# A change to a kernel

A Trainium2 kernel in raw Bass. Each change is traced through the code before it is run; then its result is given, and at the end why.

## The inputs

From the reference program:

~~~python
kernel_name = 'mk_sandwich_d2_jaxref_r8_893c63'
~~~

The reference program's inputs, by name, type and shape:

~~~text
L0_attn_x: float32 [4, 512, 256]
L0_attn_A_log: float32 [256, 16]
L0_attn_D: float32 [256]
L0_attn_W_xproj: float32 [96, 256]
L0_attn_W_dt: float32 [256, 64]
L0_attn_b_dt: float32 [256]
L0_ffn_gamma: float32 [256]
L0_ffn_beta: float32 [256]
L0_ffn_weight: float32 [256, 256]
L0_ffn_bias: float32 [256]
L0_ffn_alpha: float32 [256]
L1_attn_W_delta: float32 [256, 128]
L1_attn_W_dt: float32 [128, 256]
L1_attn_b_dt: float32 [256]
L1_attn_W_B: float32 [256, 16]
L1_attn_W_C: float32 [256, 16]
L1_attn_A_log: float32 [256, 16]
L1_attn_D: float32 [256]
L1_ffn_gate_w: float32 [16, 256]
L1_ffn_w1: float32 [16, 176, 256]
L1_ffn_w2: float32 [16, 256, 176]
L1_ffn_w3: float32 [16, 176, 256]
L1_ffn_sw1: float32 [352, 256]
L1_ffn_sw2: float32 [256, 352]
L1_ffn_sw3: float32 [352, 256]
~~~

## The kernel

This version passes the check below. Parts that the changes do not touch are left out, as marked.

~~~python
import concourse.bass as bass
from concourse import mybir
from contextlib import ExitStack
F32 = mybir.dt.float32
BF16 = mybir.dt.bfloat16
U32 = mybir.dt.uint32
ALU = mybir.AluOpType
ACT = mybir.ActivationFunctionType
AX = mybir.AxisListType
P = 128
D = 256
H = D // P
BATCH, SEQ = 4, 512
T = BATCH * SEQ
C = T // P
CQ = 4
Q = C // CQ
N = 16
RANK = (64, 128)
E = 16
ES = 18
INTER = 176
IR = INTER - P
SR = 2 * INTER - 2 * P
EPS = 1e-5
UNITS = N * H
STEPS = BATCH * N
STATE_RING, ABAR_RING, CREP_RING, V_RING, B_RING = 8, 4, 4, 4, 4
TILES = 2 * T // P + E - 1
# ... lines 30 to 39 stand in the diff
            return ctx.enter_context(nc.sbuf_tensor(name, shape, dt))
        def sem(name):
            return ctx.enter_context(nc.semaphore(name))
        X = sb("residual", [P, C, D])
        tok_a = sb("tok_a", [P, C, D])
        feat_a = sb("feat_a", [P, H, T])
        arena = sb("arena", [P, 3 * H * T // 1])
        dtT = arena[:, 0:H * T].rearrange("p (h t) -> p h t", h=H)
# ... lines 48 to 54 stand in the diff
        rings = sb("rings", [P, ring_end + 2 * T])
        crep = rings[:, 0:CREP_RING * SEQ].rearrange("p (r t) -> p r t", r=CREP_RING)
        abar = rings[:, CREP_RING * SEQ:(CREP_RING + ABAR_RING) * SEQ].rearrange("p (r t) -> p r t", r=ABAR_RING)
        bcT = rings[0:2 * N, ring_end:ring_end + T]
        v_ring = rings[:, ring_end:ring_end + V_RING * CQ * D].rearrange("p (r c d) -> p r c d", r=V_RING, c=CQ)
        dtpT = rings[:, ring_end + T:ring_end + 2 * T]
        f_moe = rings[:, 0:C * D].rearrange("p (c d) -> p c d", c=C)
        tile_x = rings[:, C * D:C * D + LOADS * D].rearrange("p (r d) -> p r d", r=LOADS)
        tile_y = rings[:, C * D + LOADS * D:C * D + 2 * LOADS * D].rearrange("p (r d) -> p r d", r=LOADS)
# ... lines 64 to 72 left out
        wdt_sb = [sb(f"wdt_sb{l}", [RANK[l], D]) for l in range(2)]
        bdt_sb = [sb(f"bdt_sb{l}", [P, H]) for l in range(2)]
        gamma_sb, beta_sb, bias_sb, alpha_sb = (sb(f"{n}_sb", [P, H]) for n in ("gamma", "beta", "bias", "alpha"))
        fw_sb = sb("fw_sb", [P, H, D])
        fw_sign = sb("fw_sign", [P, H, D], BF16)
        fw_signT = sb("fw_signT", [P, H, D], BF16)
        gatew_sb = sb("gatew_sb", [P, H, E])
# ... lines 80 to 90 stand in the diff
            size = 1
            for n in shape:
                size *= n
            view = route[:, cut[0]:cut[0] + size]
            cut[0] += size
            return view.rearrange("p (a b) -> p a b", a=shape[0])
        onehot = [part(C, E), part(C, E)]
        picked = part(C, E)
        chunk_count, chunk_end = part(E, C), part(E, C)
        more_rows = part(E, E)
# ... lines 101 to 106 stand in the diff
        tile_ef = sb("tile_ef", [P, TILES])
        tile_e = sb("tile_e", [P, TILES], U32)
        y_k = [tok_a, w13_sb[:, 0].rearrange("p e i -> p (e i)")[:, 0:C * D].rearrange("p (c d) -> p c d", c=C)]
        st6 = sb("st6", [P, C, 6])
        mom = sb("mom", [P, C, 2])
        std = sb("std", [P, C])
        rstd, shift = sb("rstd", [P, C]), sb("shift", [P, C])
        eps_sb = sb("eps_sb", [P, 1])
        probs = sb("probs", [P, C, E])
        row = sb("row", [P, C])
        top8 = sb("top8", [P, C, 8])
        top8i = sb("top8i", [P, C, 8], U32)
# ... lines 119 to 125 stand in the diff
        a_signT = early[:, C * D:3 * C * D // 2].bitcast(BF16).rearrange("p (h t) -> p h t", h=H)
        w_buf = early[:, 2 * C * D:3 * C * D].rearrange("p (h t) -> p h t", h=H)
        bank = [ctx.enter_context(nc.psum_tensor(f"bank{i}", [P, 512], F32)) for i in range(8)]
        ysum = bank[4:6]
        ysum_of = [bank[4:6], bank[6:8]]
        work = bank[6:8]
        logits = [b[:, 0:CQ * E].rearrange("p (c e) -> p c e", c=CQ) for b in bank[2:2 + Q]]
        ld_ident, ld_ffn, ld_gate, ld_w13, ld_w2, stored = (
            sem(n) for n in ("ld_ident", "ld_ffn", "ld_gate", "ld_w13", "ld_w2", "stored"))
        ld_x = [sem(f"ld_x{q}") for q in range(Q)]
        ld_ssm = [sem(f"ld_ssm{l}") for l in range(2)]
        dve_done = sem("dve_done")
        var_ready, std_ready = sem("var_ready"), sem("std_ready")
        scale_ready = sem("scale_ready")
        norm_ready = sem("norm_ready")
        tr_ready, tr_copied = sem("tr_ready"), sem("tr_copied")
        ytr_ready, ytr_copied = sem("ytr_ready"), sem("ytr_copied")
        ftr_ready, ftr_copied = sem("ftr_ready"), sem("ftr_copied")
        y_normed, r_normed, m_normed, y_added, r_added = (
            sem(n) for n in ("y_normed", "r_normed", "m_normed", "y_added", "r_added"))
        g_normed = sem("g_normed")
        scaled, ftok_ready, ftok_copied = sem("scaled"), sem("ftok_ready"), sem("ftok_copied")
        proj_ready, proj_copied = sem("proj_ready"), sem("proj_copied")
        pre_ready, pre_used = sem("pre_ready"), sem("pre_used")
        exp_ready, w_ready, err_ready, ln_ready = (
            sem(n) for n in ("exp_ready", "w_ready", "err_ready", "ln_ready"))
        dt_ready, u_ready, u0_ready = sem("dt_ready"), sem("u_ready"), sem("u0_ready")
        a_exp_ready, a_ready = sem("a_exp_ready"), sem("a_ready")
        bc_copied, btok_ready, btok_copied = sem("bc_copied"), sem("btok_ready"), sem("btok_copied")
        utr_ready, utr_copied = sem("utr_ready"), sem("utr_copied")
        c_stored = [sem(f"c_stored{q}") for q in range(Q)]
        crep_loaded = [sem(f"crep_loaded{k}") for k in range(CREP_RING)]
        v_ready, v_dve_ready = sem("v_ready"), sem("v_dve_ready")
# ... lines 159 to 164 stand in the diff
        ffn_ready = sem("ffn_ready")
        gate_ready, sm_in, sm_out = sem("gate_ready"), sem("sm_in"), sem("sm_out")
        up_ready, silu_ready, gated_ready, gT_ready, gT_copied, moe_ready, moe_copied = (
            sem(n) for n in ("up_ready", "silu_ready", "gated_ready", "gT_ready", "gT_copied", "moe_ready", "moe_copied"))
        onehot_ready, prefix_ready, slots_ready, experts_ready = (
            sem(n) for n in ("onehot_ready", "prefix_ready", "slots_ready", "experts_ready"))
        zeros_ready, sorted_zeroed, sorted_ready = sem("zeros_ready"), sem("sorted_zeroed"), sem("sorted_ready")
        x_loaded = [sem(f"x_loaded{k}") for k in range(LOADS)]
        y_stored = [sem(f"y_stored{k}") for k in range(LOADS)]
# ... lines 174 to 187 stand in the diff
        def norm_of(name, l):
            return {"y_add": (f_tok[l - 1], f_tok[l - 1], y_normed), "f_norm": (tok_a, X, g_normed),
                    "r_add": (f_tok[0], f_tok[0], r_normed), "m_norm": (f_moe, f_moe, m_normed)}[name]
        block = ctx.enter_context(nc.Block())
        @block.sync
        def _(sp):
            for q in range(Q):
                g = slice(q * CQ, (q + 1) * CQ)
                sp.dma_start(X[:, g, :], x.rearrange("(c p) d -> p c d", p=P)[:, g, :]).then_inc(ld_x[q], 16)
                if q == 0:
                    sp.dma_start(ident[:, :], eye).then_inc(ld_ident, 16)
            for l in range(2):
                for dst, src in ((a_sb[l], a_log[l]), (dskip_sb[l], d_skip[l]), (bdt_sb[l], b_dt[l])):
                    view = src.rearrange("(h p) n -> p h n", p=P) if dst is a_sb[l] else src
                    sp.dma_start(dst[:], view).then_inc(ld_ssm[l], 16)
                sp.dma_start(win_sb[l][:, :, :], w_in[l].rearrange("(h p) r -> p h r", p=P)).then_inc(ld_ssm[l], 16)
                sp.dma_start(wdt_sb[l][:, :], w_dt[l]).then_inc(ld_ssm[l], 16)
            sp.dma_start(fw_sb[:, :, :], weight.rearrange("(h p) d -> p h d", p=P)).then_inc(ld_ffn, 16)
            for dst, src in ((gamma_sb, gamma), (beta_sb, beta), (bias_sb, bias), (alpha_sb, alpha)):
                sp.dma_start(dst[:, :], src).then_inc(ld_ffn, 16)
# ... lines 208 to 215 stand in the diff
                    sp.wait_ge(bc_copied, l * Q + q + 1)
                    sp.dma_start(c_rows[l][:, t], bcT[N:2 * N, t]).then_inc(c_stored[q], 16)
            def load_c(l, s):
                b, n = s // N, s % N
                if n == 0:
                    sp.wait_ge(c_stored[b], 16 * (l + 1))
                if s >= CREP_RING or l:
                    sp.wait_ge(hc_ready, l * BATCH * UNITS + H * (s + 1 - CREP_RING))
                sp.dma_start(crep[:, s % CREP_RING, :], c_rows[l][n, b * SEQ:(b + 1) * SEQ].partition_broadcast(P))\
                  .then_inc(crep_loaded[s % CREP_RING], 16)
            store_c(0)
            sp.wait_ge(zeros_ready, 1)
            for s in range(STEPS):
                load_c(0, s)
                lo, hi = s * TILES // STEPS, (s + 1) * TILES // STEPS
                if hi > lo:
                    sp.dma_start(x_tiles[lo:hi].rearrange("t p d -> (t p) d"), zeros[:, :]).then_inc(sorted_zeroed, 16)
            store_c(1)
            for s in range(STEPS):
                load_c(1, s)
                if s == 0:
                    sp.wait_ge(dt_ready, 2 * BATCH * H)
                if s % 2 == 0:
                    for e in range(s // 2 * ES // (STEPS // 2), (s // 2 + 1) * ES // (STEPS // 2)):
                        sp.dma_start(w13_sb[:, :, e, :], w13[e].rearrange("(h p) i -> p h i", p=P)).then_inc(ld_w13, 16)
            sp.wait_ge(ytr_copied, 2 * Q * H)
# ... lines 242 to 270 stand in the diff
            sp.wait_ge(stored, 16 * C // 2)
        @block.vector
        def _(dve):
            steps = [0]
            norms = [0]
            stat_of = {}
            def done(ins, times=1):
                steps[0] += times
                return ins.then_inc(dve_done, 1)
            def settle():
                dve.wait_ge(dve_done, steps[0])
            def stat(src, q, ready=None, count=0, each=1):
# ... lines 283 to 288 left out
                for c in range(q * CQ, (q + 1) * CQ):
                    ins = dve.bn_aggr(mom[:, c, :], st6[:, c, :])
                ins.then_inc(var_ready, 1)
# ... lines 292 to 306 left out
            def stage(name, q, l):
# ... lines 308 to 350 left out
                elif name == "g_stat":
# ... lines 352 to 356 left out
                    dve.tensor_tensor(mom[:, g, 1], mom[:, g, 1], rstd[:, g], ALU.mult).then_inc(var_ready, 1)
# ... lines 358 to 361 left out
                elif name == "f_mm":
                    for h in range(H):
                        dve.wait_ge(ffn_ready, q * H + h + 1)
                        dve.tensor_scalar(feat_a[:, h, t], bank[4 + h][:, :], bias_sb[:, h:h + 1], alpha_sb[:, h:h + 1],
                                          ALU.add, ALU.mult).then_inc(scaled, 1)
# ... lines 367 to 376 left out
                elif name == "pick":
# ... lines 378 to 382 left out
                    done(dve.tensor_tensor(probs[:, g, :], probs[:, g, :], row[:, g].unsqueeze(2).to_broadcast([P, CQ, E]),
                                           ALU.mult))
                    settle()
                    for c in range(q * CQ, (q + 1) * CQ):
                        done(dve.max(top8[:, c, :], probs[:, c, :]))
                    settle()
                    for c in range(q * CQ, (q + 1) * CQ):
                        done(dve.max_index(top8i[:, c, :], top8[:, c, :], probs[:, c, :]))
                    settle()
# ... lines 392 to 398 stand in the diff
                    settle()
                    dve.tensor_tensor(picked[:, g, :], onehot[0][:, g, :], onehot[1][:, g, :], ALU.add).then_inc(onehot_ready, 1)
            def ssm_weights(l):
                dve.wait_ge(ld_ssm[l], 80)
                dve.wait_ge(a_exp_ready, l + 1)
                dve.tensor_scalar(a_sb[l][:, :, :], a_sb[l][:, :, :], -1.0, None, ALU.mult).then_inc(a_ready, 1)
            def b_columns(l):
                dve.wait_ge(btok_ready, l + 1)
                dve.tensor_copy(b_tok[:, :, :], bank[0][:, :].rearrange("p (c k) -> p c k", c=C)[:, :, 0:N])\
# ... lines 408 to 415 left out
            def y_out(l, b):
                dve.wait_ge(state_free, l * BATCH * UNITS + (b + 1) * UNITS)
                for h in range(H):
                    t = slice(b * SEQ, (b + 1) * SEQ)
                    dve.scalar_tensor_tensor(yT[:, h, t], feat_a[:, h, t], dskip_sb[l][:, h:h + 1], ysum_of[b % 2][h][:, :],
                                             ALU.mult, ALU.add).then_inc(ysum_free, 1)
            def scan(l):
# ... lines 423 to 426 left out
                dve.wait_ge(utr_copied, (l + 1) * Q * 2)
                dve.wait_ge(btok_copied, l + 1)
                input_part(l, 0)
                for s in range(STEPS):
                    for h in range(H):
# ... lines 432 to 436 left out
                        dve.tensor_tensor_scan(state[:, u % STATE_RING, :], abar[:, u % ABAR_RING, :], bank[u % B_RING][:, :],
                                               0.0, ALU.mult, ALU.add).then_inc(h_ready, 1)
# ... lines 439 to 462 left out
            for h in range(H):
                ins = dve.tensor_scalar(fw_sb[:, h, :], fw_sb[:, h, :], mom[:, h, 0:1], None, ALU.subtract)
# ... lines 465 to 475 left out
            shared_done = [0]
            def shared_gates(n):
                for i in range(shared_done[0], shared_done[0] + n):
                    dve.wait_ge(silu_ready, i + 1)
                    c, g = i // 2, i % 2
                    dve.tensor_tensor(gated[:, c % 2, g * INTER:(g + 1) * INTER], silu[:, g, :], bank[g][:, INTER:2 * INTER],
                                      ALU.mult).then_inc(gated_ready, 1)
                shared_done[0] += n
# ... lines 484 to 507 left out
            for k in range(2):
                done(dve.tensor_tensor(slot_k, slot, onehot[k], ALU.mult))
                settle()
                done(dve.tensor_reduce(slot_f[:, k, :], slot_k, AX.X, ALU.add))
                settle()
                dve.tensor_copy(slot_u[k][:, :], slot_f[:, k, :]).then_inc(slots_ready, 1)
            shared_gates(2)
            done(dve.tensor_tensor(past_end, tile_end[:, :].unsqueeze(1).to_broadcast([P, TILES, E]),
                                   iota_tile.unsqueeze(2).to_broadcast([P, TILES, E]), ALU.is_le))
            settle()
# ... lines 518 to 523 stand in the diff
            def tile_gate(at, i):
                dve.wait_ge(tsilu_ready, at(i + 1))
                dve.tensor_tensor(gated[:, i % 2, 0:INTER], silu[:, i % 2, :], bank[i % 2][:, INTER:2 * INTER],
                                  ALU.mult).then_inc(tgated_ready, 1)
            def tile_out(at, i):
                if i >= LOADS:
                    dve.wait_ge(y_stored[i % LOADS], at.stored(i))
                dve.wait_ge(ty_ready, at(i + 1))
                dve.tensor_copy(tile_y[:, i % LOADS, :], ysum[i % 2][:, 0:D]).then_inc(ty_copied, 1)
# ... lines 533 to 541 left out
            tile_out(Tile(), TILES - 1)
            for name, q in combine:
                if name == "gates":
                    shared_gates(2 * (SHARED_FIRST + q) - shared_done[0])
                elif name == "m_add":
                    dve.wait_ge(moe_copied, (q + 1) * CQ)
                    for j in range(CQ + 1):
                        for k, c in ((0, q * CQ + j), (1, q * CQ + j - 1)):
# ... lines 550 to 556 stand in the diff
                                                          f_moe[:, c, :], ALU.mult, ALU.add))
                    settle()
                elif name == "m_stat":
                    stat(f_moe, q)
                elif name == "m_norm":
                    scale(name, q)
                else:
                    for c in range(q * CQ, (q + 1) * CQ, 2):
                        dve.wait_ge(m_normed, c + 2)
                        dve.tensor_tensor(X[:, c:c + 2, :], X[:, c:c + 2, :], f_moe[:, c:c + 2, :], ALU.add).then_inc(out_ready, 1)
        @block.scalar
        def _(act):
# ... lines 569 to 581 left out
            def stage(name, q, l):
# ... lines 583 to 589 left out
                elif name == "turn":
                    for h in range(H):
                        act.wait_ge(tr_ready, k * H + h + 1)
                        act.activation(feat_a[:, h, t], work[h][:, :], ACT.Copy).then_inc(tr_copied, 1)
                elif name == "proj":
                    act.wait_ge(proj_ready, 2 * k + 1)
                    act.activation(dtpT[0:RANK[l], t], bank[0][0:RANK[l], :], ACT.Copy).then_inc(proj_copied, 1)
                    act.wait_ge(proj_ready, 2 * k + 2)
                    act.activation(bcT[:, t], bank[1][0:2 * N, :], ACT.Copy).then_inc(bc_copied, 1)
# ... lines 599 to 641 left out
            def scan(l):
                base = l * BATCH * UNITS
                def input_part(s):
# ... lines 645 to 647 left out
                    for j in range(CQ - (s % 2 == 0)):
                        c = b * CQ + j
                        ins = act.activation(v_ring[:, s % V_RING, j, :], tok_a[:, c, :], ACT.Copy, scale=b_tok[:, c, n:n + 1])
# ... lines 651 to 663 left out
                act.wait_ge(utr_copied, (l + 1) * Q * 2)
# ... lines 665 to 684 left out
            def shared(lo, hi):
                for c in range(lo, hi + 2):
                    if c < hi:
                        for g in range(2):
                            act.wait_ge(up_ready, 2 * c + g + 1)
                            act.activation(silu[:, g, :], bank[g][:, 0:INTER], ACT.Silu).then_inc(silu_ready, 1)
                    if lo <= c - 1 < hi:
                        k = (c - 1) % 2
                        act.wait_ge(gT_ready, c)
                        act.activation(gatedT[:, k, 0:2, :], bank[2 + k][:, 0:2 * P].rearrange("p (a b) -> p a b", a=2), ACT.Copy)
                        act.activation(gatedT[0:SR, k, 2, :], bank[2 + k][0:SR, 2 * P:3 * P], ACT.Copy).then_inc(gT_copied, 1)
                    if c - 2 >= lo:
                        act.wait_ge(moe_ready, c - 1)
# ... lines 698 to 704 stand in the diff
                    act.activation(silu[:, (i + 1) % 2, :], bank[(i + 1) % 2][:, 0:INTER], ACT.Silu).then_inc(tsilu_ready, 1)
# ... lines 706 to 711 stand in the diff
            for name, q in combine:
                stage(name, q, 2)
        @block.gpsimd
        def _(pool):
            def product(l):
                base = l * BATCH * UNITS
                for u in range(BATCH * UNITS):
# ... lines 719 to 723 left out
                    pool.tensor_tensor(s, s, crep[:, k % CREP_RING, :], ALU.mult).then_inc(hc_ready, 1)
            def stage(name, q, l):
                g = slice(q * CQ, (q + 1) * CQ)
                if name in ("y_add", "r_add"):
                    f, f_normed, x_added = (f_tok[l - 1], y_normed, y_added) if name == "y_add" else (f_tok[0], r_normed, r_added)
                    for c in range(q * CQ, (q + 1) * CQ):
                        n = ((l - 1) * C if name == "y_add" else 0) + c + 1
                        pool.wait_ge(f_normed, n)
                        pool.tensor_tensor(X[:, c, :], X[:, c, :], f[:, c, :], ALU.add).then_inc(x_added, 1)
                elif name == "dt":
                    k = l * Q + q
# ... lines 735 to 740 stand in the diff
            for name, q in [*in_turn(out_of_ssm + ffn + into_ssm), *in_turn(softplus)]:
                stage(name, q, 1)
# ... lines 743 to 763 stand in the diff
                t = slice(q * SEQ, (q + 1) * SEQ)
                k = l * Q + q
                if name == "turn":
                    pe.wait_ge(norm_ready, (k + 1) * CQ)
                    if k:
                        pe.wait_ge(tr_copied, k * H)
                    for h in range(H):
                        for j in range(CQ):
                            ins = pe.transpose(work[h][:, j * P:(j + 1) * P], tok_a[:, q * CQ + j, h * P:(h + 1) * P],
                                               ident[:, :])
                        ins.then_inc(tr_ready, 1)
                elif name == "proj":
                    r = RANK[l]
                    if q == 0:
                        pe.wait_ge(ld_ssm[l], 80)
                        if l:
                            pe.wait_ge(ftok_copied, Q * 2)
# ... lines 781 to 784 left out
                    for h in range(H):
                        ins = pe.matmul(bank[0][0:r, :], win_sb[l][:, h, 0:r], feat_a[:, h, t], start=h == 0, stop=h == H - 1)
                    ins.then_inc(proj_ready, 1)
                    for h in range(H):
                        ins = pe.matmul(bank[1][0:2 * N, :], win_sb[l][:, h, r:r + 2 * N], feat_a[:, h, t],
                                        start=h == 0, stop=h == H - 1)
                    ins.then_inc(proj_ready, 1)
                elif name == "pre":
                    pe.wait_ge(proj_copied, k + 1)
                    if l and q == 0:
                        pe.wait_ge(ftr_copied, Q * H)
                    if k:
                        pe.wait_ge(pre_used, k * H)
                    for h in range(H):
                        pe.matmul(bank[2 + h][:, :], wdt_sb[l][:, h * P:(h + 1) * P], dtpT[0:RANK[l], t],
# ... lines 800 to 806 stand in the diff
                        for h in range(H):
                            ins = pe.matmul(logits[q][:, j, :], feat_a[:, h, c * P:(c + 1) * P], gatew_sb[:, h, :],
                                            start=h == 0, stop=h == H - 1)
                    ins.then_inc(gate_ready, 1)
                elif name == "u_turn":
                    pe.wait_ge(u0_ready, k + 1)
                    pe.wait_ge(u_ready, k + 1)
                    for j in range(2):
                        if q:
                            pe.wait_ge(utr_copied, (k - 1) * 2 + j + 1)
                        for i in range(2):
                            c = q * CQ + 2 * j + i
                            for h in range(H):
                                ins = pe.transpose(bank[4 + j][:, (i * H + h) * P:(i * H + h + 1) * P],
                                                   uT[:, h, c * P:(c + 1) * P], ident[:, :])
                        ins.then_inc(utr_ready, 1)
                elif name == "y_turn":
                    pe.wait_ge(ysum_free, ((l - 1) * BATCH + q + 1) * H)
                    if q:
                        pe.wait_ge(ytr_copied, ((l - 1) * Q + q) * H)
                    for j in range(2):
                        for i in range(2):
                            c = q * CQ + 2 * j + i
                            for h in range(H):
                                ins = pe.transpose(bank[j][:, (i * H + h) * P:(i * H + h + 1) * P],
                                                   yT[:, h, c * P:(c + 1) * P], ident[:, :])
                        ins.then_inc(ytr_ready, 1)
                elif name == "f_turn":
                    if q == 0:
                        pe.wait_ge(fsign_out, 1)
                        for i in range(H):
                            for h in range(H):
                                o = bank[4][:, 0:D].bitcast(BF16)[:, i * D + h * P:i * D + (h + 1) * P]
                                ins = pe.transpose(o, fw_sign[:, h, i * P:(i + 1) * P], ident_bf[:, :])
                        ins.then_inc(fwT_ready, 1)
# ... lines 842 to 844 left out
                    for h in range(H):
                        for j in range(CQ):
                            ins = pe.transpose(bank[2 + h][:, j * P:(j + 1) * P], tok_a[:, q * CQ + j, h * P:(h + 1) * P],
                                               ident[:, :])
                        ins.then_inc(ftr_ready, 1)
                elif name == "f_mm":
# ... lines 851 to 855 left out
                    for i in range(H):
                        for h in range(H):
                            ins = pe.matmul(bank[4 + i][:, :], fw_signT[:, h, i * P:(i + 1) * P], a_signT[:, h, t],
                                            start=h == 0, stop=h == H - 1)
                        ins.then_inc(ffn_ready, 1)
                elif name == "f_back":
                    pe.wait_ge(scaled, (q + 1) * H)
                    pe.wait_ge(ytr_copied if q == 0 else ftok_copied, Q * 2 if q == 0 else q * 2)
                    for j in range(2):
                        for i in range(2):
                            c = q * CQ + 2 * j + i
                            for h in range(H):
                                ins = pe.transpose(bank[j][:, (i * H + h) * P:(i * H + h + 1) * P],
                                                   feat_a[:, h, c * P:(c + 1) * P], ident[:, :])
                        ins.then_inc(ftok_ready, 1)
            def scan(l):
                base = l * BATCH * UNITS
                def inputs(u):
# ... lines 874 to 880 left out
                    for j in range(CQ):
                        ins = pe.transpose(bank[u % B_RING][:, j * P:(j + 1) * P], v_ring[:, s % V_RING, j, h * P:(h + 1) * P],
                                           ident[:, :])
                    ins.then_inc(b_ready, 1)
# ... lines 885 to 892 left out
                pe.wait_ge(utr_copied, (l + 1) * Q * 2)
# ... lines 894 to 899 left out
            def b_columns(l):
                pe.wait_ge(bc_copied, (l + 1) * Q)
                for c in range(C):
                    ins = pe.transpose(bank[0][:, c * 2 * N:(c + 1) * 2 * N], bcT[:, c * P:(c + 1) * P], ident[0:2 * N, 0:2 * N])
                ins.then_inc(btok_ready, 1)
# ... lines 905 to 919 left out
            def up(xT, e, k):
                for h in range(H):
                    ins = pe.matmul(bank[k][:, 0:2 * INTER], xT[h], w13_sb[:, h, e, :], start=h == 0, stop=h == H - 1)
                return ins
            def turn(k):
                pe.transpose(bank[2 + k][:, 0:P], gated[:, k, 0:P], ident[:, :])
# ... lines 926 to 939 stand in the diff
                                pe.wait_ge(gated_ready, 2 * c - 1 + g)
                            up([feat_a[:, h, c * P:(c + 1) * P] for h in range(H)], E + g, g).then_inc(up_ready, 1)
                    if c == 0:
                        expert_rows()
                    if lo <= c - 1 < hi:
                        k = (c - 1) % 2
                        pe.wait_ge(gated_ready, 2 * c)
                        for a in range(3):
                            m = P if a < 2 else SR
                            ins = pe.transpose(bank[2 + k][0:m, a * P:(a + 1) * P], gated[:, k, a * P:a * P + m], ident[:, :])
                        ins.then_inc(gT_ready, 1)
                    if c - 2 >= lo:
# ... lines 952 to 957 left out
                        pe.matmul(ysum[k][:, 0:D], gatedT[0:SR, k, 2, :], w2_last, start=False, stop=True).then_inc(moe_ready, 1)
# ... lines 959 to 961 left out
            def tile_step(at, i):
                if 0 <= i + 1 < TILES:
                    pe.reg_load(expert_reg[(i + 1) % LOADS], tile_e[0:1, at.slice(i + 1)])
                if i + 2 < TILES:
                    j = i + 2
                    pe.wait_ge(x_loaded[j % LOADS], at.loaded(j))
                    for h in range(H):
                        if h and i >= 3:
                            pe.wait_ge(ty_copied, at(i - 2))
                        ins = pe.transpose(work[j % 2][:, h * P:(h + 1) * P], tile_x[:, j % LOADS, h * P:(h + 1) * P], ident[:, :])
                    ins.then_inc(xt_ready, 1)
                if 0 <= i + 1 < TILES:
                    pe.wait_ge(xt_copied, at(i + 2))
                    up([tile_xT[:, (i + 1) % 2, h, :] for h in range(H)], bass.ds(expert(i + 1), 1), (i + 1) % 2).then_inc(tup_ready, 1)
                if i >= 0:
                    pe.wait_ge(tgated_ready, at(i + 1))
                    turn(i % 2).then_inc(tgT_ready, 1)
                if i >= 1:
                    tile_down(at, i - 1)
            def tile_down(at, i):
                if i >= TILES - 3:
                    pe.wait_ge(ty_copied, i - 1)
                pe.wait_ge(tgT_copied, at(i + 1))
                down(i % 2, bass.ds(expert(i), 1), i % 2, True, True).then_inc(ty_ready, 1)
            pe.wait_ge(ld_w13, 16 * ES)
            pe.wait_ge(ld_w2, 64)
# ... lines 988 to 993 stand in the diff
            shared(SHARED_FIRST, C)
def in_turn(stages):
    for step in range(len(stages) + Q - 1):
        for q in reversed(range(Q)):
            if 0 <= step - q < len(stages):
                yield stages[step - q], q
class Tile:
    def __init__(self, m=None):
        self.m = m
    def __call__(self, i):
        return i if self.m is None else self.m * LOADS + i
    def loaded(self, i):
        n = 16 * (i // LOADS + 1)
        return n if self.m is None else self.m * 16 + n
    def stored(self, i):
        n = 16 * (i // LOADS)
        return n if self.m is None else self.m * 16 + n
    def slice(self, i):
        return slice(i, i + 1) if self.m is None else bass.ds(self.m * LOADS + i, 1)
def run_tiles(engine, step):
    first = LOADS + 2
    rounds = (TILES - 2 - first) // LOADS
# ... lines 1016 to 1022 left out
def kernel(**inputs):
# ... lines 1024 to 1030 left out
    arrays = {
        "x": i["L0_attn_x"].reshape(T, D),
        "eye": np.eye(P, dtype=np.float32),
        "a_log0": i["L0_attn_A_log"], "a_log1": i["L1_attn_A_log"],
        "d_skip0": i["L0_attn_D"].reshape(H, P).T, "d_skip1": i["L1_attn_D"].reshape(H, P).T,
        "w_in0": i["L0_attn_W_xproj"].T,
        "w_in1": np.concatenate([i["L1_attn_W_delta"], i["L1_attn_W_B"], i["L1_attn_W_C"]], axis=1),
        "w_dt0": i["L0_attn_W_dt"].T, "w_dt1": i["L1_attn_W_dt"],
        "b_dt0": i["L0_attn_b_dt"].reshape(H, P).T, "b_dt1": i["L1_attn_b_dt"].reshape(H, P).T,
        "weight": i["L0_ffn_weight"],
# ... lines 1041 to 1047 stand in the diff
    arrays = {k: np.ascontiguousarray(v) for k, v in arrays.items()}
    nc = bacc.Bacc("TRN2", target_bir_lowering=False, num_devices=1)
    ap = {k: nc.dram_tensor(k, v.shape, mb.dt.from_np(v.dtype), kind="ExternalInput").ap() for k, v in arrays.items()}
    for k in ("a_log", "d_skip", "w_in", "w_dt", "b_dt"):
# ... lines 1052 to 1059 stand in the diff
~~~

## The check

Each version is built for the chip and then run in the instruction-level simulator with its race detector on. The run must end, and the outputs must be finite and agree with the reference within bounds. A version can fail by a data race, a semaphore race, a deadlock, NaN or inf, wrong values, a read of memory that it has not written, or a refusal by the build. The simulator fills memory that was never written with NaN and refuses most reads of bytes that still belong to an earlier tile.

## Change 1, to the kernel above

~~~diff
--- before.py
+++ after.py
@@ -30,10 +30,11 @@
 LOADS = 4
 AHEAD = 2
 SUM_LAG = 6
+INVERSE_AT = 11
 SHARED_FIRST = 13
 ZERO_TILES = 2
 def sandwich_kernel(nc, x, eye, a_log, d_skip, w_in, w_dt, b_dt, gamma, beta, weight, bias, alpha,
-                    gate_wt, upper, counts, w13, w2, w2s, c_rows, x_sorted, y_sorted, out):
+                    gate_wt, upper, counts, w13, w2, w2s, row_id, c_rows, x_sorted, y_tok, out):
     ctx = ExitStack()
     with ctx:
         def sb(name, shape, dt=F32):
@@ -48,7 +49,7 @@
         uT = arena[:, H * T:2 * H * T].rearrange("p (h t) -> p h t", h=H)
         state = arena[:, 2 * H * T:2 * H * T + STATE_RING * SEQ].rearrange("p (r t) -> p r t", r=STATE_RING)
         w2a = arena[:, 0:ES * D].rearrange("p (e d) -> p e d", e=ES)
-        w2b = arena[0:IR, ES * D:2 * ES * D].rearrange("p (e d) -> p e d", e=ES)
+        w2b = arena[:, ES * D:2 * ES * D].rearrange("p (e d) -> p e d", e=ES)
         w2_last = arena[0:SR, (ES + E) * D:(ES + E + 1) * D]
         yT = uT
         ring_end = 2 * CREP_RING * SEQ
@@ -80,11 +81,14 @@
         upper_sb = sb("upper_sb", [P, P])
         ones = sb("ones", [P, P])
         zeros = sb("zeros", [P, D])
-        counts_sb = sb("counts_sb", [P, 2 * E + TILES + E * C])
+        counts_sb = sb("counts_sb", [P, 2 * E + TILES + E * C + P + 2 * C])
         iota_e = counts_sb[:, 0:E]
         iota_rows = counts_sb[:, E:2 * E]
         iota_tile = counts_sb[:, 2 * E:2 * E + TILES]
-        not_first = counts_sb[:, 2 * E + TILES:]
+        not_first = counts_sb[:, 2 * E + TILES:2 * E + TILES + E * C]
+        iota_p = counts_sb[:, 2 * E + TILES + E * C:2 * E + TILES + E * C + P]
+        iota_block = counts_sb[:, 2 * E + TILES + E * C + P:].rearrange("p (k c) -> p k c", k=2)
+        row_sb = sb("row_sb", [P, 1])
         route = arena[:, 2 * ES * D:]
         cut = [0]
         def part(*shape):
@@ -101,6 +105,17 @@
         past_end = part(TILES, E)
         slot = part(C, E)
         slot_k = part(C, E)
+        inv_tile = route[:, 3 * C * E:3 * C * E + 2 * C * TILES].bitcast(BF16).rearrange("p (k c i) -> p k c i", k=2, c=C)
+        inv_at = C * D + 2 * LOADS * D + 2 * D
+        inv_p1 = rings[:, inv_at:inv_at + C * P // 2].bitcast(BF16).rearrange("p (c i) -> p c i", c=C)
+        inv_p0 = [r.bitcast(BF16).rearrange("p (c i) -> p c i", c=C // 2)
+                  for r in (rings[:, inv_at + C * P // 2:inv_at + 3 * C * P // 4],
+                            route[:, 3 * C * E + 2 * C * TILES:3 * C * E + 2 * C * TILES + C * P // 4])]
+        inv_p = [(inv_p0[0], slice(0, C // 2)), (inv_p0[1], slice(C // 2, C)), (inv_p1, slice(0, C))]
+        slot_part = sb("slot_part", [P, 2, C], U32)
+        slot_tile, slot_row = (sb(n, [P, 2, C]) for n in ("slot_tile", "slot_row"))
+        inv_sb = sb("inv_sb", [P, TILES])
+        dest = sb("dest", [P, TILES], U32)
         tiles_e, tile_end, row0 = (sb(n, [P, E]) for n in ("tiles_e", "tile_end", "row0"))
         slot_f = sb("slot_f", [P, 2, C])
         slot_u = [sb(f"slot_u{k}", [P, C], U32) for k in range(2)]
@@ -119,7 +134,7 @@
         top2 = sb("top2", [P, C, 2])
         silu = sb("silu", [P, 2, INTER])
         gated = sb("gated", [P, 2, 2 * INTER])
-        gatedT = sb("gatedT", [P, 2, 3, P])
+        gatedT = sb("gatedT", [P, 2, 4, P])
         early = w13_sb[:, :, :, :].rearrange("p h e i -> p (h e i)")
         f_tok = [early[:, 0:C * D].rearrange("p (c d) -> p c d", c=C),
                  rings[:, ring_end:ring_end + C * D].rearrange("p (c d) -> p c d", c=C)]
@@ -159,6 +174,7 @@
         abar_ready, b_ready, h_ready, hc_ready = (
             sem(n) for n in ("abar_ready", "b_ready", "h_ready", "hc_ready"))
         state_free = sem("state_free")
+        w2_cleared, gT_cleared = sem("w2_cleared"), sem("gT_cleared")
         ysum_free = sem("ysum_free")
         fsign_in, fsign_out, fwT_ready, fwT_copied = (
             sem(n) for n in ("fsign_in", "fsign_out", "fwT_ready", "fwT_copied"))
@@ -174,14 +190,15 @@
         xt_ready, xt_copied, tup_ready, tsilu_ready, tgated_ready, tgT_ready, tgT_copied, ty_ready, ty_copied = (
             sem(n) for n in ("xt_ready", "xt_copied", "tup_ready", "tsilu_ready", "tgated_ready", "tgT_ready",
                              "tgT_copied", "ty_ready", "ty_copied"))
-        y_gathered = [sem(f"y_gathered{c}") for c in range(C)]
+        y_loaded = [sem(f"y_loaded{q}") for q in range(Q)]
+        inverse_in, inverse_ready, rows_ready = sem("inverse_in"), sem("inverse_ready"), sem("rows_ready")
         out_ready = sem("out_ready")
         into_ssm = ["x_stat", "x_norm", "turn", "proj", "pre", "err"]
         softplus = ["log", "dt", "u_turn"]
         out_of_ssm = ["y_turn", "y_stat", "y_add"]
         ffn = ["f_stat", "g_stat", "f_norm", "f_turn", "f_mm", "f_back", "r_stat", "r_add"]
         routing = ["x_stat", "x_norm", "turn", "gate", "softmax", "pick"]
-        combine = [("gates", C - SHARED_FIRST), ("m_add", 0), ("m_add", 1),
+        combine = [("gates", 1), ("m_add", 0), ("gates", 2), ("m_add", 1), ("gates", C - SHARED_FIRST),
                    ("m_stat", 0), ("m_stat", 1), ("m_add", 2), ("m_norm", 0), ("m_stat", 2), ("m_norm", 1),
                    ("m_add", 3), ("m_out", 0), ("m_stat", 3), ("m_norm", 2), ("m_out", 1), ("m_norm", 3),
                    ("m_out", 2), ("m_out", 3)]
@@ -208,8 +225,8 @@
             sp.dma_start(gatew_sb[:, :, :], gate_wt.rearrange("(h p) e -> p h e", p=P)).then_inc(ld_gate, 16)
             sp.dma_start(upper_sb[:, :], upper).then_inc(ld_gate, 16)
             sp.dma_start(counts_sb[:, :], counts.partition_broadcast(P)).then_inc(ld_gate, 16)
+            sp.dma_start(row_sb[:, :], row_id).then_inc(ld_gate, 16)
             x_tiles = x_sorted.rearrange("(t p) d -> t p d", p=P)
-            y_tiles = y_sorted.rearrange("(t p) d -> t p d", p=P)
             def store_c(l):
                 for q in range(Q):
                     t = slice(q * SEQ, (q + 1) * SEQ)
@@ -242,29 +259,20 @@
             sp.dma_start(w2a[:, E:ES, :], w2s[0:2 * P, :].rearrange("(k p) d -> p k d", p=P)).then_inc(ld_w2, 16)
             sp.dma_start(w2_last, w2s[2 * P:2 * INTER, :]).then_inc(ld_w2, 16)
             sp.dma_start(w2a[:, 0:E, :], w2[:, 0:P, :].rearrange("e p d -> p e d")).then_inc(ld_w2, 16)
-            sp.dma_start(w2b[:, 0:E, :], w2[:, P:INTER, :].rearrange("e p d -> p e d")).then_inc(ld_w2, 16)
+            sp.wait_ge(w2_cleared, 1)
+            sp.dma_start(w2b[0:IR, 0:E, :], w2[:, P:INTER, :].rearrange("e p d -> p e d")).then_inc(ld_w2, 16)
             sp.wait_ge(sorted_ready, 16 * 2 * C)
-            def tile_load(at, i):
+            for i in range(TILES):
                 if i >= LOADS:
-                    sp.wait_ge(xt_ready, at(i - LOADS + 1))
-                sp.dma_start(tile_x[:, i % LOADS, :], x_tiles[at.slice(i)].rearrange("t p d -> (t p) d"))\
-                  .then_inc(x_loaded[i % LOADS], 16)
-            def tile_store(at, i):
-                sp.wait_ge(ty_copied, at(i + 1))
-                sp.dma_start(y_tiles[at.slice(i)].rearrange("t p d -> (t p) d"), tile_y[:, i % LOADS, :])\
-                  .then_inc(y_stored[i % LOADS], 16)
-            lead = LOADS + 3
-            rounds = (TILES - lead) // LOADS
-            for i in range(lead):
-                tile_load(Tile(), i)
-            with sp.Fori(0, rounds) as m:
-                for i in range(LOADS):
-                    tile_load(Tile(m), lead + i)
-                    tile_store(Tile(m), i)
-            for i in range(rounds * LOADS, TILES):
-                if i + lead < TILES:
-                    tile_load(Tile(), i + lead)
-                tile_store(Tile(), i)
+                    sp.wait_ge(xt_ready, i - LOADS + 1)
+                sp.dma_start(tile_x[:, i % LOADS, :], x_sorted[i * P:(i + 1) * P, :]).then_inc(x_loaded[i % LOADS], 16)
+            for k in range(LOADS):
+                sp.wait_ge(y_stored[k], 16 * len(range(k, TILES, LOADS)))
+            for q in range(Q):
+                for k in range(2):
+                    first = (1 + k * C + q * CQ) * P
+                    sp.dma_start(y_k[k][:, q * CQ:(q + 1) * CQ, :],
+                                 y_tok[first:first + CQ * P, :].rearrange("(c p) d -> p c d", p=P)).then_inc(y_loaded[q], 16)
             for c in range(0, C, 2):
                 sp.wait_ge(out_ready, c // 2 + 1)
                 sp.dma_start(out.rearrange("(c p) d -> p c d", p=P)[:, c:c + 2, :], X[:, c:c + 2, :]).then_inc(stored, 16)
@@ -392,7 +400,7 @@
                     done(dve.tensor_copy(top2[:, g, :], top8i[:, g, 0:2]))
                     settle()
                     if q == 0:
-                        dve.wait_ge(ld_gate, 48)
+                        dve.wait_ge(ld_gate, 64)
                     for k in range(2):
                         done(dve.tensor_tensor(onehot[k][:, g, :], iota_e.unsqueeze(1).to_broadcast([P, CQ, E]),
                                                top2[:, g, k:k + 1].to_broadcast([P, CQ, E]), ALU.is_equal))
@@ -518,6 +526,38 @@
             done(dve.tensor_reduce(tile_ef[:, :], past_end, AX.X, ALU.add))
             settle()
             dve.tensor_scalar(tile_e[:, :], tile_ef[:, :], float(E - 1), None, ALU.min).then_inc(experts_ready, 1)
+            shared_gates(2)
+            for k in range(2):
+                done(dve.tensor_scalar(slot_part[:, k, :], slot_u[k][:, :], 7, None, ALU.logical_shift_right))
+            settle()
+            done(dve.tensor_copy(slot_tile[:, :, :], slot_part[:, :, :]))
+            settle()
+            for k in range(2):
+                done(dve.scalar_tensor_tensor(slot_row[:, k, :], slot_tile[:, k, :], -float(P), slot_f[:, k, :], ALU.mult, ALU.add))
+            settle()
+            for k in range(2):
+                for part_p, g in inv_p[2 * k:2 * k + 2]:
+                    n = g.stop - g.start
+                    done(dve.tensor_tensor(part_p, iota_p.unsqueeze(1).to_broadcast([P, n, P]),
+                                           slot_row[:, k, g].unsqueeze(2).to_broadcast([P, n, P]), ALU.is_equal))
+                shared_gates(2)
+                done(dve.tensor_tensor(inv_tile[:, k, :, TILES:], iota_tile.unsqueeze(1).to_broadcast([P, C, TILES]),
+                                       slot_tile[:, k, :].unsqueeze(2).to_broadcast([P, C, TILES]), ALU.is_equal))
+                settle()
+                dve.tensor_tensor(inv_tile[:, k, :, 0:TILES], inv_tile[:, k, :, TILES:],
+                                  iota_block[:, k, :].unsqueeze(2).to_broadcast([P, C, TILES]), ALU.mult).then_inc(inverse_in, 1)
+                dve.wait_ge(inverse_in, 2 * k + 1)
+                dve.tensor_scalar(inv_tile[:, k, :, TILES:], inv_tile[:, k, :, TILES:], row_sb[:, 0:1], None,
+                                  ALU.mult).then_inc(inverse_in, 1)
+                shared_gates(2)
+            def token_rows():
+                dve.wait_ge(inverse_ready, 1)
+                done(dve.tensor_copy(inv_sb[:, :], work[1][:, TILES:2 * TILES]))
+                settle()
+                dve.scalar_tensor_tensor(dest[:, :], work[1][:, 0:TILES], float(P), inv_sb[:, :], ALU.mult, ALU.add)\
+                   .then_inc(rows_ready, 1)
+            shared_gates(2 * INVERSE_AT + 2 - shared_done[0])
+            token_rows()
             def tile_in(at, i):
                 dve.wait_ge(xt_ready, at(i + 1))
                 dve.tensor_copy(tile_xT[:, i % 2].rearrange("p h t -> p (h t)"), work[i % 2][:, 0:D]).then_inc(xt_copied, 1)
@@ -550,7 +590,7 @@
                             if not 0 <= c - q * CQ < CQ:
                                 continue
                             if k == 0:
-                                dve.wait_ge(y_gathered[c], 16 * 2)
+                                dve.wait_ge(y_loaded[q], 16 * 2)
                             else:
                                 dve.wait_ge(dve_done, steps[0] - (j < CQ))
                             done(dve.scalar_tensor_tensor(f_moe[:, c, :], y_k[k][:, c, :], top8[:, c, k:k + 1],
@@ -698,7 +738,7 @@
                         act.activation(f_moe[:, c - 2, :], ysum[c % 2][:, 0:D], ACT.Copy).then_inc(moe_copied, 1)
             def turned_out(k):
                 act.activation(gatedT[:, k, 0, :], bank[2 + k][:, 0:P], ACT.Copy)
-                return act.activation(gatedT[0:IR, k, 1, :], bank[2 + k][0:IR, P:2 * P], ACT.Copy)
+                return act.activation(gatedT[0:IR, k, 3, :], bank[2 + k][0:IR, P:2 * P], ACT.Copy)
             def tile_step(at, i):
                 if 0 <= i + 1 < TILES:
                     act.wait_ge(tup_ready, at(i + 2))
@@ -706,6 +746,7 @@
                 if i >= 0:
                     act.wait_ge(tgT_ready, at(i + 1))
                     turned_out(i % 2).then_inc(tgT_copied, 1)
+            act.wait_ge(gT_cleared, 1)
             shared(0, SHARED_FIRST)
             run_tiles(act, tile_step)
             shared(SHARED_FIRST, C)
@@ -735,6 +776,7 @@
                     t = slice(q * SEQ, (q + 1) * SEQ)
                     pool.wait_ge(dt_ready, (k + 1) * H)
                     pool.tensor_tensor(uT[:, H - 1, t], dtT[:, H - 1, t], feat_a[:, H - 1, t], ALU.mult).then_inc(u_ready, 1)
+            pool.memset(gatedT[:, :, :, :], 0.0).then_inc(gT_cleared, 1)
             for name, q in [*in_turn(into_ssm), *in_turn(softplus)]:
                 stage(name, q, 0)
             product(0)
@@ -743,21 +785,19 @@
             product(1)
             for name, q in in_turn(out_of_ssm + routing):
                 stage(name, q, 2)
+            pool.wait_ge(ytr_copied, 2 * Q * H)
+            pool.memset(arena[:, ES * D:(ES + E) * D], 0.0).then_inc(w2_cleared, 1)
             pool.wait_ge(sorted_zeroed, 16 * TILES)
             for k in range(2):
                 pool.wait_ge(slots_ready, k + 1)
                 for c in range(C):
                     pool.indirect_dma_start(out=x_sorted, out_offset=bass.IndirectOffsetOnAxis(ap=slot_u[k][:, c:c + 1], axis=0),
                                             in_=tok_a[:, c, :], in_offset=None).then_inc(sorted_ready, 16)
-            pool.wait_ge(sorted_ready, 16 * 2 * C)
-            for k in range(LOADS):
-                pool.wait_ge(y_stored[k], 16 * len(range(k, TILES, LOADS)))
-            for q in range(Q):
-                for c in range(q * CQ, (q + 1) * CQ):
-                    for k in range(2):
-                        pool.indirect_dma_start(out=y_k[k][:, c, :], out_offset=None, in_=y_sorted,
-                                                in_offset=bass.IndirectOffsetOnAxis(ap=slot_u[k][:, c:c + 1], axis=0))\
-                            .then_inc(y_gathered[c], 16)
+            pool.wait_ge(rows_ready, 1)
+            for i in range(TILES):
+                pool.wait_ge(ty_copied, i + 1)
+                pool.indirect_dma_start(out=y_tok, out_offset=bass.IndirectOffsetOnAxis(ap=dest[:, i:i + 1], axis=0),
+                                        in_=tile_y[:, i % LOADS, :], in_offset=None).then_inc(y_stored[i % LOADS], 16)
         @block.tensor
         def _(pe):
             def stage(name, q, l):
@@ -800,7 +840,7 @@
                                   start=True, stop=True).then_inc(pre_ready, 1)
                 elif name == "gate":
                     if q == 0:
-                        pe.wait_ge(ld_gate, 48)
+                        pe.wait_ge(ld_gate, 64)
                     pe.wait_ge(tr_copied, (k + 1) * H)
                     for j in range(CQ):
                         c = q * CQ + j
@@ -926,14 +966,23 @@
                 return pe.transpose(bank[2 + k][0:IR, P:2 * P], gated[:, k, P:INTER], ident[:, :])
             def down(o, e, k, first, last):
                 pe.matmul(ysum[o][:, 0:D], gatedT[:, k, 0, :], w2a[:, e, :], start=first, stop=False)
-                return pe.matmul(ysum[o][:, 0:D], gatedT[0:IR, k, 1, :], w2b[:, e, :], start=False, stop=last)
+                return pe.matmul(ysum[o][:, 0:D], gatedT[:, k, 3, :], w2b[:, e, :], start=False, stop=last)
             def expert_rows():
                 pe.wait_ge(onehot_ready, Q)
                 flat = picked.rearrange("p c e -> p (c e)")
                 pe.matmul(work[0][:, 0:C * E], upper_sb[:, :], flat, start=True, stop=True)
                 pe.matmul(work[1][:, 0:C * E], ones[:, :], flat, start=True, stop=True).then_inc(prefix_ready, 1)
+            def inverse():
+                pe.wait_ge(inverse_in, 4)
+                for k in range(2):
+                    for c in range(C):
+                        ins = pe.matmul(work[1][:, 0:2 * TILES], (inv_p1[:, c, :] if k else inv_p0[c // (C // 2)][:, c % (C // 2), :]), inv_tile[:, k, c, :],
+                                        start=k == 0 and c == 0, stop=k == 1 and c == C - 1)
+                ins.then_inc(inverse_ready, 1)
             def shared(lo, hi):
                 for c in range(lo, hi + 2):
+                    if c == INVERSE_AT + 1 and lo == 0:
+                        inverse()
                     if c < hi:
                         for g in range(2):
                             if c:
@@ -988,6 +1037,7 @@
             shared(0, SHARED_FIRST)
             pe.wait_ge(moe_copied, SHARED_FIRST)
             pe.wait_ge(experts_ready, 1)
+            pe.wait_ge(rows_ready, 1)
             run_tiles(pe, tile_step)
             tile_down(Tile(), TILES - 1)
             pe.wait_ge(ty_copied, TILES)
@@ -1041,7 +1091,8 @@
         **{n: i[f"L0_ffn_{n}"].reshape(H, P).T for n in ("gamma", "beta", "bias", "alpha")},
         "gate_wt": i["L1_ffn_gate_w"].T, "upper": np.triu(np.ones((P, P), np.float32), 1),
         "counts": np.concatenate([np.arange(E), P * np.arange(E), np.arange(TILES),
-                                  np.arange(E * C) % C != 0]).astype(np.float32),
+                                  np.arange(E * C) % C != 0, np.arange(P), 1 + np.arange(2 * C)]).astype(np.float32),
+        "row_id": np.arange(P).reshape(P, 1).astype(np.float32),
         "w13": np.concatenate([w1, w3], axis=1).transpose(0, 2, 1), "w2": i["L1_ffn_w2"].transpose(0, 2, 1),
         "w2s": i["L1_ffn_sw2"].T,
     }
@@ -1052,8 +1103,8 @@
         ap[k] = [ap.pop(f"{k}{l}") for l in range(2)]
     ap["out"] = nc.dram_tensor("out", (T, D), F32, kind="ExternalOutput").ap()
     ap["c_rows"] = [nc.dram_tensor(f"c_rows{l}", (N, T), F32, kind="Internal").ap() for l in range(2)]
-    for k in ("x_sorted", "y_sorted"):
-        ap[k] = nc.dram_tensor(k, (TILES * P, D), F32, kind="Internal").ap()
+    ap["x_sorted"] = nc.dram_tensor("x_sorted", (TILES * P, D), F32, kind="Internal").ap()
+    ap["y_tok"] = nc.dram_tensor("y_tok", ((2 * C + 1) * P, D), F32, kind="Internal").ap()
     sandwich_kernel(nc, **ap)
     r = launch(nc, [arrays], core_ids=[0])
     return r.results[0]["out"].reshape(BATCH, SEQ, D)
~~~

### Trace

1. Hunks in order.
- Constant `INVERSE_AT = 11`; arguments `row_id`, `y_tok` replace `y_sorted`.
- `w2b` becomes 128 partitions. `counts_sb` grows by P + 2C; `row_sb` is new.
- Views `inv_tile`, `inv_p0`, `inv_p1` in `route` and `rings`; new `slot_part`, `slot_tile`, `slot_row`, `inv_sb`, `dest`.
- `gatedT` gets a fourth slot.
- Semaphores `w2_cleared`, `gT_cleared`, `y_loaded`, `inverse_in`, `inverse_ready`, `rows_ready`; `combine` is reordered.
- SP: a fourth `ld_gate` load, a `w2_cleared` wait, static tile loads, y loads.
- DVE: a wait of 64, the inverse build, `token_rows`, the `y_loaded` wait.
- ACT: slot 3 and a `gT_cleared` wait.
- Pool: two memsets, scatters into `y_tok` in place of gathers.
- PE: full-height `down`, `inverse()`, a `rows_ready` wait.
- Host: new arrays and the `y_tok` tensor.

2. Do the new ring views fit? `inv_at` = 4096 + 2048 + 512 = 6656 floats. `inv_p1` takes 1024, to 7680; `inv_p0[0]` takes 512, to 8192. The ring has 4096 + 4096 = 8192, so it ends exactly. `tile_x` and `tile_y` cover 4096 to 6144. The line placing `tile_xT` is left out; the skipped 512 floats equal its size. The older owner is `f_tok[1]` (4096 to 8192), read by Pool in `y_add`. The routing statistics precede the slots and depend on the added X, so those reads are over.

3. `route` starts at 9216 and holds 3072 floats. `inv_tile` is 768 to 2272 (2·16·94 bf16 = 1504 floats), and `inv_p0[1]` is 2272 to 2784. `onehot` and `picked` occupy 0 to 768 and are untouched. Overwritten are `chunk_count` through `slot_k`. Their last printed reads, the reduces of `slot_k` and `past_end`, are each under `done` followed by `settle()`. The overwrite is ordered.

4. Is `slot_u` ordered before the shift that reads it? The copy only increments `slots_ready`. Afterwards the `past_end` operation and its reduce carry `done`, each followed by `settle()`. The Trainium skill's PSUM page calls the VectorE queue strict FIFO, and these waits cover later instructions of that queue, so the copy is behind them. `slot_tile` and `slot_row` are settled too. In the loop, the one-hot is settled before the multiply reads it, and the in-place scale waits `inverse_in` at 2k+1: 1, then 3. Each value is reached only by the preceding multiply.

5. Are the values exact? The bf16 entries are 0 or 1, blocks 1 to 32, and rows 0 to 127, all exact in bf16. The stationary operand is [token, slot row] and the moving one is [token, 94], giving [slot row, 94] in `work[1]`. Each real slot has one token, so `dest` = 128·(1+kC+c) + p. SP reads `first = (1 + k * C + q * CQ) * P`, the same layout. A slot without a token gets dest 0, which is in block 0 and never loaded. The maximum is 33·128 − 1, inside `y_tok`. `counts` is 16+16+47+256+128+32 long, matching `counts_sb`.

6. Legality: matmul operands are both bf16, and the output is fp32 in one bank (376 bytes). The final `scalar_tensor_tensor` has one PSUM input and SBUF `inv_sb`, which meets the one-PSUM-tensor rule. The shift runs on U32 with immediate 7; raw-bit mode gives an exact shift. SBUF growth is about 2.5 KB; the whole total cannot be formed because allocations are left out.

7. Bank 7: `expert_rows` wrote it, and DVE consumed that before producing slots. `inverse()` waits `inverse_in` 4 and is one accumulation group. PE does not touch `work` again until `pe.wait_ge(rows_ready, 1)`, whose increment is on the last DVE reader. No bank conflict there.

8. Can the gates deadlock? At c = 12 PE first runs `inverse()`. It has issued ups for chunks 0 to 11, hence gates 0 to 23 can run. Printed calls to `shared_gates(2)` before `inverse_in` 4 are one old, one new and four in the loop: 12 gates. Calls in the left-out lines are unknown; up to six would fit. DVE then fills to 24 and waits `inverse_ready`. PE needs no gate beyond 22 before it and up(12) then needs 23 and 24. The cycle does not close on printed lines.

9. `combine`: gates go to 28, `m_add` 0 needs `moe_copied` 4, gates to 30, `m_add` 1 needs 8, then gates to 32. The first thirteen chunks already supply 13. `y_loaded` depends on the tile stage alone, not on the late shared chunks, so PE may stall but resumes.

10. Zero padding: does `down` read anything unwritten? Slot 3 of `gatedT` is cleared at Pool's start; ACT waits `gT_cleared` and later writes rows 0 to 47 only. The shared path uses slots 0 to 2. For `w2b`, the memset covers 4608 to 8704, and SP loads rows 0 to 47 after `w2_cleared`. `w2_last` begins at 34·256 = 8704, so the earlier load does not overlap. Old owners `yT` and the start of `state` are finished by `ytr_copied` 16, reached through `ysum_free` and `state_free`. `ld_w2` still totals 64.

11. Tile loop: load i waits `xt_ready` i−3, so tile i−4 has been transposed. Pool scatters i after `ty_copied` i+1; DVE reuses `tile_y` after `y_stored` 16·(i//4). For i = 0, 20 and 46 the slots are 0, 0 and 2, with no cycle. SP waits 12 increments of 16 on slots 0 to 2 and 11 on slot 3, total 47, before y loads. `y_k[1]` covers the first 4096 floats; late shared experts start at 16·352 = 5632. `tok_a` was released by SP's `sorted_ready` wait.

12. Remaining suspicion: do padding slots race on row 0 of `y_tok`? Scatters i and i+1 have no wait between them, only i and i+4 through `y_stored`. Partial and trailing tiles have dest 0, so neighbouring scatters may both write that row. The DMA page says same-queue DMAs are not ordered, and that a duplicate index in one DMA keeps one writer. So a real unordered pair exists in DRAM. Its bytes are never read, so values are unaffected. Whether the detector resolves indirect rows is not shown. The unchanged back-to-back scatters into `x_sorted` show only that it does not charge whole-tensor overlap; they had distinct rows, so they do not close this.

13. Weighing: the printed build, ordering, reuse and index arithmetic close, with no certain fault. The riskiest access is the scatter into dump row 0; value safety is closed by `first = (1 + k * C + q * CQ) * P`, which skips it, while a race report remains possible. The left-out gate counts are a smaller risk. The forecast is a pass, with a DRAM race as the main alternative.

Verdict before the run: it passes the check (chance of passing: 66 in 100).

### Result

The version failed with a data race.

~~~text
RaceCondition: Single-core race (core 0)
WRITE(y_tok) without proper synchronization with prior op WRITE(y_tok) that updates y_stored1 to 16, but this WRITE only waited on y_stored1 >= 0. Both are SDMA packets (numbered per (queue, engine) ring, over the whole run, in the order their producers registered them): prior is packets on SWDGE queue 0 (qPoolDynamic) engines 8,9,10,11,12,13,14,15 (#33 on engine 0); current is packets on SWDGE queue 0 (qPoolDynamic) engines 0,1,2,3,4,5,6,7,8,9,10,11,12,13,14,15 (#36 on engine 0): the two DMAs spray these bytes over their engines differently (or the simulator does not know which engine moves w [cut]
Prior Instruction I-5591 :  PL DMACopy out=[dt.float32@y_tok_set:[[256, 4224], [1, 256]]] in=[dt.float32@rings_set+5376:[[8192, 128], [1, 256]], dt.uint32@dest_set+1:[[47, 128], [1, 1]], R[Pool_last_index_5589]] queue=qPoolDynamic mode=Copy oob_is_err=True cce_op=AluOpType.bypass single_packet=False ant_dge_precooked=False  update:S[y_stored1]+=16
Current Instruction I-5603 :  PL DMACopy out=[dt.float32@y_tok_set:[[256, 4224], [1, 256]]] in=[dt.float32@rings_set+5120:[[8192, 128], [1, 256]], dt.uint32@dest_set+4:[[47, 128], [1, 1]], R[Pool_last_index_5601]] queue=qPoolDynamic mode=Copy oob_is_err=True cce_op=AluOpType.bypass single_packet=False ant_dge_precooked=False  update:S[y_stored0]+=16
~~~

## Trying a fix

Step 12 found this: `dest` is 0 for every empty slot. The prior write is tile 1 (`dest` +1, `y_stored1`), the current one tile 4 (`dest` +4, waited `y_stored1` >= 0); the message is cut. Distinct dump rows cure it, duplicates inside one scatter included, and keep scatters overlapping.

~~~diff
--- before.py
+++ after.py
@@ -271,5 +271,5 @@
             for q in range(Q):
                 for k in range(2):
-                    first = (1 + k * C + q * CQ) * P
+                    first = (TILES + k * C + q * CQ) * P
                     sp.dma_start(y_k[k][:, q * CQ:(q + 1) * CQ, :],
                                  y_tok[first:first + CQ * P, :].rearrange("(c p) d -> p c d", p=P)).then_inc(y_loaded[q], 16)
@@ -552,6 +552,13 @@
                 shared_gates(2)
             def token_rows():
+                done(dve.scalar_tensor_tensor(tile_ef[:, :], iota_tile, float(P), row_sb[:, 0:1].to_broadcast([P, TILES]),
+                                              ALU.mult, ALU.add))
+                settle()
                 dve.wait_ge(inverse_ready, 1)
                 done(dve.tensor_copy(inv_sb[:, :], work[1][:, TILES:2 * TILES]))
+                done(dve.scalar_tensor_tensor(tile_ef[:, :], work[1][:, 0:TILES], 0.0, tile_ef[:, :],
+                                              ALU.is_equal, ALU.mult))
+                settle()
+                done(dve.tensor_tensor(inv_sb[:, :], inv_sb[:, :], tile_ef[:, :], ALU.add))
                 settle()
                 dve.scalar_tensor_tensor(dest[:, :], work[1][:, 0:TILES], float(P), inv_sb[:, :], ALU.mult, ALU.add)\
@@ -1092,5 +1099,5 @@
         "gate_wt": i["L1_ffn_gate_w"].T, "upper": np.triu(np.ones((P, P), np.float32), 1),
         "counts": np.concatenate([np.arange(E), P * np.arange(E), np.arange(TILES),
-                                  np.arange(E * C) % C != 0, np.arange(P), 1 + np.arange(2 * C)]).astype(np.float32),
+                                  np.arange(E * C) % C != 0, np.arange(P), TILES + np.arange(2 * C)]).astype(np.float32),
         "row_id": np.arange(P).reshape(P, 1).astype(np.float32),
         "w13": np.concatenate([w1, w3], axis=1).transpose(0, 2, 1), "w2": i["L1_ffn_w2"].transpose(0, 2, 1),
@@ -1105,5 +1112,5 @@
     ap["c_rows"] = [nc.dram_tensor(f"c_rows{l}", (N, T), F32, kind="Internal").ap() for l in range(2)]
     ap["x_sorted"] = nc.dram_tensor("x_sorted", (TILES * P, D), F32, kind="Internal").ap()
-    ap["y_tok"] = nc.dram_tensor("y_tok", ((2 * C + 1) * P, D), F32, kind="Internal").ap()
+    ap["y_tok"] = nc.dram_tensor("y_tok", ((TILES + 2 * C) * P, D), F32, kind="Internal").ap()
     sandwich_kernel(nc, **ap)
     r = launch(nc, [arrays], core_ids=[0])
~~~

Empty slot p of tile i now goes to row 128·i + p, below 47·128, while tokens use blocks 47 to 78, exact in bf16. All 6016 destinations differ, and the SP loads follow the new base. `tile_ef` is reused after its last printed read, so SBUF does not grow; each new operation reads one PSUM tensor and is settled. The remaining risks are the broadcast operand form and a later fault that the race hid. Chance of passing: 84 in 100.

The patched version passed the check.

The run confirms that distinct destinations remove the race; the version was not run on a chip. The patch cures the fault and leaves the scatters' waits as they were. It gives up space, since `y_tok` grows from 33 to 79 blocks, and adds three Vector operations before `rows_ready`. The forecast's "each new operation reads one PSUM tensor" is false: the `is_equal` one does, the other two read none. No other printed scatter shares a dump row.

## Why change 1 failed

The deciding rule is the check's own: two accesses to the same memory, at least one a write, must be ordered, whether or not the bytes are read later. The DMA page agrees that queue order does not order writes.

Before the change, tile stores went to `y_tiles[at.slice(i)]`, a separate block of rows for each tile, so padding rows never met.

A chip's output would not be harmed: the failing version's lowest `first` is 128, so row 0 is never loaded. By the DMA page, a row repeated within one DMA keeps one writer's data (not run on a chip).

The trace in hindsight. Step 12 found the cause: "So a real unordered pair exists in DRAM." It then said "Its bytes are never read", so values are unaffected, and left a race report possible; step 13 forecast a pass. The check makes no exception for such bytes.

The step left open whether the detector resolves indirect rows, yet its own facts leaned against a pass. The scatters into `x_sorted` go unflagged with distinct rows, which fits a detector that follows rows, and the patched version passes with the waits between scatters unchanged. Had the step listed what scatter 4 is ordered after, it would have found only scatter 0, leaving 1, 2 and 3 free. The neighbouring pair it feared is not the one reported.

Step 4 closed the `slot_u` read by strict FIFO together with waits on later Vector instructions, and that conclusion holds. The Vector page says program order alone does not make a same-engine read safe, but that a semaphore does, so the waits on those later instructions carry the step. The counts in steps 2, 3, 6 and 11 recount correctly. Step 8 counts one call too many before `inverse_in` 4: the loop's last `shared_gates(2)` comes after the scale that brings it to 4, so five printed calls, 10 gates, precede it. The sixth still precedes the fill to 24, so its conclusion stands.

To carry over. When a scatter sends its padding to one dump row, list which earlier scatters the waits really order before each one. An unordered overlap fails this check even if the row is never read.
